# A change to a kernel

A Trainium2 kernel in raw Bass. Each change is traced through the code before it is run; then its result is given, and at the end why.

## The inputs

From the reference program:

~~~python
kernel_name = 'mk_seq_postln_d2_jaxref_r4_8dbd4f'
~~~

The reference program's inputs, by name, type and shape:

~~~text
L0_attn_u: float32 [1, 4096, 256]
L0_attn_W_in: float32 [1160, 256]
L0_attn_conv_w: float32 [640, 1, 4]
L0_attn_conv_b: float32 [640]
L0_attn_dt_bias: float32 [8]
L0_attn_A_log: float32 [8]
L0_attn_D: float32 [8]
L0_attn_norm_w: float32 [512]
L0_attn_W_out: float32 [256, 512]
L0_ffn_cn_w1: float32 [256, 256]
L0_ffn_cn_b1: float32 [256]
L0_ffn_cn_w2: float32 [256, 128]
L0_ffn_cn_b2: float32 [128]
L0_ffn_cn_w3: float32 [128, 64]
L0_ffn_cn_b3: float32 [64]
L0_ffn_cn_w4: float32 [64, 1]
L0_ffn_cn_b4: float32 [1]
L0_ffn_gc_w1: float32 [256, 128]
L0_ffn_gc_b1: float32 [128]
L0_ffn_gc_w2: float32 [128, 64]
L0_ffn_gc_b2: float32 [64]
L0_ffn_gc_w3: float32 [64, 1]
L0_ffn_gc_b3: float32 [1]
L0_ffn_adaptive_range: float32 [1]
L1_attn_w_in: float32 [512, 256]
L1_attn_b_in: float32 [512]
L1_attn_w_dt: float32 [256, 256]
L1_attn_b_dt: float32 [256]
L1_attn_A_log: float32 [256, 16]
L1_attn_w_B: float32 [16, 256]
L1_attn_b_B: float32 [16]
L1_attn_w_C: float32 [16, 256]
L1_attn_b_C: float32 [16]
L1_attn_D: float32 [256]
L1_attn_w_out: float32 [256, 256]
L1_attn_b_out: float32 [256]
L1_attn_gamma: float32 [256]
L1_attn_beta: float32 [256]
L1_ffn_ln_gamma: float32 [256]
L1_ffn_ln_beta: float32 [256]
L1_ffn_fc1_q: int32 [256, 1024]
L1_ffn_fc1_scales: float32 [2, 1024]
L1_ffn_fc1_bias: float32 [1024]
L1_ffn_fc2_q: int32 [1024, 256]
L1_ffn_fc2_scales: float32 [8, 256]
L1_ffn_fc2_bias: float32 [256]
~~~

## The kernel

This version passes the check below. Parts that the changes do not touch are left out, as marked.

~~~python
# ... lines 1 to 7 stand in the diff
ACT = mybir.ActivationFunctionType
P = 128
T, DM = 4096, 256
TB = 512
NB = T // TB
CH = 128
NC = TB // CH
KD = DM // P
DI, DS, NH, HD, TAPS = 512, 64, 8, 64, 4
NX = (DI + 2 * DS) // P
DIN = 2 * DI + 2 * DS + NH
NS = 16
# ... lines 20 to 22 left out
EPS = 1e-5
# ... lines 24 to 26 left out
           ("f_gamma", KD), ("f_beta", KD), ("f_b1", KF)]
EVERYWHERE = [("cn_b4", 1), ("gc_b3", 1), ("adaptive_range", 1), ("dt_bias", NH), ("A_log", NH), ("D", NH),
              ("c_gamma", DM), ("c_beta", DM), ("c_b_out", DM), ("f_b2", DM)]
PE, SA, VE, PO, SP = "pe", "act", "dve", "pool", "sp"
DMAS = 16
# ... lines 32 to 37 stand in the diff
    def __init__(self, top, name, build):
        self.name, self.sem, self.count, self.place = name, {}, {}, {}
        self.steps = [[], []]
        for parity in (0, 1):
            self.building = self.steps[parity]
            build(self, parity)
        for step in self.steps[0]:
            engine, label, n = step[0], step[1], step[4]
            if n:
                self.sem[label] = [top.sem(f"{name}_{label}{q}") for q in (0, 1)]
                self.place[label] = (None, n)
            else:
                if engine not in self.sem:
                    self.sem[engine] = top.sem(f"{name}_{engine}")
                self.count[engine] = self.count.get(engine, 0) + 1
                self.place[label] = (engine, self.count[engine])
        top.stages[name] = self
    def do(self, engine, label, work, *after, dmas=0, alone=False):
        self.building.append((engine, label, work, after, dmas, alone))
class Program:
    def __init__(self, nc, ctx):
        self.nc, self.ctx, self.stages = nc, ctx, {}
        self.apart = self.sem("apart")
    def sem(self, name):
        return self.ctx.enter_context(self.nc.semaphore(name))
    def level(self, stage, label, block):
        engine, at = stage.place[label]
        if engine is None:
            q = block.off % 2
            return stage.sem[label][q], DMAS * at, ((block.off - q) // 2 + 2) * DMAS * at
        n = stage.count[engine]
        return stage.sem[engine], 2 * n, (block.off + 2) * n + at
    def emit(self, me, eng, work, j, seen):
        for stage, block, step in work:
            engine, label, fn, after, n, alone = step
            waited = False
            if engine != me:
                continue
            for name in after:
                name, _, lag = name.partition("@")
                of, _, what = name.rpartition(".")
                of = self.stages[of] if of else stage
                then = Block(j, block.off + int(lag or 0))
                sem, a, c = self.level(of, what, then)
                if seen.get(sem.name, 0) >= c:
                    continue
                seen[sem.name] = c
                eng.wait_ge(sem, c if j is None else j * a + c)
                waited = j is not None
                if waited and me == SP:
                    eng.sem_inc(self.apart, 1)
            if waited and (me == PO or alone):
                eng.sem_inc(self.apart, 1)
            if n:
                done = fn(eng, block)
                done = done if isinstance(done, list) else [done]
                assert len(done) == n
                for d in done:
                    d.then_inc(stage.sem[label][block.off % 2], DMAS)
            else:
# ... lines 98 to 112 stand in the diff
            for label, (engine, n) in stage.place.items():
                if engine is None and me == SP:
                    for q in (0, 1):
                        eng.sem_inc(stage.sem[label][q], DMAS * n)
# ... lines 117 to 124 stand in the diff
            self.emit(me, eng, self.body(plan, None, t), None, seen)
        with eng.Fori(0, (NB - first) // 2) as j:
            seen = {}
            for t in (first, first + 1):
                self.emit(me, eng, self.body(plan, j, t), j, seen)
# ... lines 130 to 132 left out
def build(nc, d, out):
    with ExitStack() as ctx:
        top = Program(nc, ctx)
        def sb(name, shape, dt=F32, within=ctx):
            return within.enter_context(nc.sbuf_tensor(name, shape, dt))
        def psum(within, n):
            return [within.enter_context(nc.psum_tensor(f"{n}{i}", [P, 512], F32)) for i in range(8)]
        ident, upper, below, ones = (sb(n, [P, P]) for n in ("ident", "upper", "below", "ones"))
        mhalf, sign = sb("mhalf", [P, NC]), sb("sign", [P, 1])
        x1T = sb("x1T", [P, KD, T])
# ... lines 143 to 147 left out
        vec_at = {}
        for held, names in ((columns, COLUMNS), (everywhere, EVERYWHERE)):
            at = 0
# ... lines 151 to 159 left out
        ready = top.sem("ready")
        def rows(v):
            return v.rearrange("(k p) n -> p k n", p=P)
        c_sem, w_sem = top.sem("const"), top.sem("weights")
        with nc.Block() as block:
# ... lines 165 to 169 left out
            def _(e):
                for dst, src in early:
                    e.dma_start(dst[tuple(slice(None) for _ in dst.shape)], src).then_inc(w_sem, DMAS)
                e.wait_ge(w_sem, DMAS * len(early))
            @block.gpsimd
            def _(e):
                e.memset(ident[:, :], 0.0).then_inc(c_sem, 1)
                e.memset(upper[:, :], 1.0).then_inc(c_sem, 1)
                e.memset(below[:, :], 1.0).then_inc(c_sem, 1)
                e.memset(ones[:, :], 1.0).then_inc(c_sem, 1)
                e.memset(mhalf[:, :], -0.5).then_inc(c_sem, 1)
# ... lines 181 to 191 left out
            def _(e):
                e.wait_ge(w_sem, DMAS * len(early))
                e.tensor_copy(cw4[:, :], vec_at["cn_w4"][0:64, :].to_broadcast([64, P]))
                e.tensor_copy(gw3[:, :], vec_at["gc_w3"][0:64, :].to_broadcast([64, P]))
                e.tensor_scalar(hb4[:, :], cn_b4, 0.5, None, ALU.mult)
                e.tensor_scalar(hg3[:, :], gc_b3, 0.5, None, ALU.mult)
        def layer_norm(s, tag, src, dst, st, mv, ve, rs, src_ready, dst_free, on=VE):
# ... lines 199 to 205 left out
            s.do(PO, f"{tag}_rs", lambda e, b: e.tensor_tensor(rs[:, :], ve[:, :], mhalf[:, :], ALU.pow),
                 f"{tag}_ve", f"{tag}_n{NC - 1}@-1")
            for c in range(NC):
                s.do(VE, f"{tag}_n{c}",
                     lambda e, b, c=c: e.tensor_scalar(dst(c), src(c), mv[:, c, 0:1], rs[:, c:c + 1],
# ... lines 211 to 313 stand in the diff
                                                             dtb[:, :, :].rearrange("p c h -> p (c h)"), ALU.add), "dt", "spa@-1", "spr@-1")
                s.do(SA, "spa", lambda e, b: e.activation(sp_a[:, :], sp_x[:, :], ACT.Abs), "spx", "spy@-1")
                s.do(SA, "spy", lambda e, b: e.activation(sp_y[:, :], sp_a[:, :], ACT.Exp, scale=-1.0), "spa", "spe@-1")
                s.do(SA, "spl", lambda e, b: e.activation(sp_l[:, :], sp_y[:, :], ACT.Ln, bias=1.0), "spy", "sps@-1")
                s.do(VE, "spd", lambda e, b: e.tensor_scalar(sp_d[:, :], sp_y[:, :], 1.0, -1.0, ALU.add, ALU.add), "spy", "sps@-1")
                s.do(VE, "spr", lambda e, b: e.tensor_scalar(sp_r[:, :], sp_x[:, :], 0.0, None, ALU.max), "spx", "spt@-1")
# ... lines 320 to 440 stand in the diff
                block.vector(lambda e: top.run(VE, e, plan))
                block.gpsimd(lambda e: top.run(PO, e, plan))
                block.scalar(lambda e: top.run(SA, e, plan))
        with ExitStack() as pg:
            mean, g1, g2 = sb("mean", [P, KD], within=pg), sb("g1", [P, 1], within=pg), sb("g2", [64, 1], within=pg)
            gt, k0 = sb("gt", [P, 1], within=pg), sb("k0", [P, 1], within=pg)
            pb = psum(pg, "pg")
            gv, gp, ga = top.sem("gv"), top.sem("gp"), top.sem("ga")
            with nc.Block() as block:
                @block.vector
                def _(e):
                    for k in range(KD):
                        e.reduce_sum(mean[:, k:k + 1], x1T[:, k, :], mybir.AxisListType.X).then_inc(gv, 1)
                    e.tensor_scalar(slope[:, :], rng, 0.3, None, ALU.mult).then_inc(gv, 1)
                    e.wait_ge(gv, 3)
                    e.tensor_tensor(slope[:, :], slope[:, :], sign[:, :], ALU.mult).then_inc(gv, 1)
                    e.wait_ge(ga, 3)
                    e.tensor_scalar(k0[:, :], gt[:, :], 0.7, None, ALU.mult).then_inc(gv, 1)
                    e.wait_ge(gv, 5)
                    e.tensor_scalar(shift[:, :], k0[:, :], rng[:, 0:1], 0.1, ALU.mult, ALU.add).then_inc(gv, 1)
                    e.wait_ge(gv, 6)
                    e.tensor_tensor(k0[:, :], shift[:, :], sign[:, :], ALU.mult).then_inc(gv, 1)
# ... lines 463 to 465 left out
                def _(e):
                    e.wait_ge(gv, 2)
                    for k in range(KD):
                        i = e.matmul(pb[0][:, 0:1], gc_w1[:, k, :], mean[:, k:k + 1], start=(k == 0), stop=(k == KD - 1))
                    i.then_inc(gp, 1)
                    e.wait_ge(ga, 1)
                    e.matmul(pb[1][0:64, 0:1], gc_w2[:, :], g1[:, :], start=True, stop=True).then_inc(gp, 1)
                    e.wait_ge(ga, 2)
                    e.matmul(pb[2][:, 0:1], gw3[:, :], g2[:, :], start=True, stop=True).then_inc(gp, 1)
                @block.scalar
                def _(e):
                    e.wait_ge(gp, 1)
                    e.activation(g1[:, :], pb[0][:, 0:1], ACT.Gelu, bias=gc_b1[:, 0:1], scale=1.0 / T).then_inc(ga, 1)
                    e.wait_ge(gp, 2)
                    e.activation(g2[:, :], pb[1][0:64, 0:1], ACT.Gelu, bias=gc_b2[0:64, :]).then_inc(ga, 1)
                    e.wait_ge(gp, 3)
                    e.activation(gt[:, :], pb[2][:, 0:1], ACT.Tanh, bias=hg3[:, 0:1], scale=0.5).then_inc(ga, 1)
        with ExitStack() as pc:
# ... lines 484 to 492 left out
            ws = [(w_xz, rows(d["c_w_inT"])), (w_dt, rows(d["c_w_dtT"])), (w_o, rows(d["c_w_outT"]))]
            with ExitStack() as pq:
# ... lines 495 to 498 left out
                with nc.Block() as block:
                    @block.sync
                    def _(e):
# ... lines 502 to 518 left out
                    def _(e):
                        e.memset(sel[:, :, :], 0.0).then_inc(aa, 1)
                        for g in range(3):
                            e.wait_ge(aa, g + 1)
                            e.affine_select(out=sel[:, :, :], in_=sel[:, :, :], compare_op=ALU.not_equal, fill=1.0,
                                            base=-2 * NS * g, pattern=[[-1, 2 * NS], [0, P]], channel_multiplier=1).then_inc(aa, 1)
                    @block.scalar
                    def _(e):
                        e.wait_ge(pv, 1)
                        e.activation(A[:, :, :].rearrange("p k n -> p (k n)"), vec_at["c_A_log"], ACT.Exp).then_inc(pv, 1)
                    @block.vector
                    def _(e):
# ... lines 531 to 583 left out
                        def mm(e, b, m=m, src=src):
                            for k in range(KD):
                                i = e.matmul(pb[m][:, :], cn_w1[:, k, m * P:(m + 1) * P], src(b, k), start=(k == 0), stop=(k == KD - 1))
                            return i
# ... lines 588 to 602 left out
                        s.do(VE, f"t{k}_{y}", lambda e, b, k=k, src=src: e.tensor_tensor(tw[:, k, :], cS[:, :], src(b, 1 - k), ALU.mult), f"cs{y}", last("add"))
# ... lines 604 to 618 left out
            def scan_in(s, q):
                def project(m, bank):
                    def mm(e, b):
                        for k in range(KD):
                            i = e.matmul(bank[:, :], w_xz[:, k, m * P:(m + 1) * P], x2T[:, k, :], start=(k == 0), stop=(k == KD - 1))
                        return i
# ... lines 625 to 634 left out
                for m in range(KD):
                    def mm(e, b, m=m):
                        for k in range(KD):
                            i = e.matmul(pb[2][:, :], w_dt[:, k, m * P:(m + 1) * P], xc[:, k, :], start=(k == 0), stop=(k == KD - 1))
                        return i
# ... lines 640 to 652 left out
                s.do(VE, "ve", lambda e, b: e.tensor_tensor(vec(vd[:, :, :]), vec(va[:, :, :]), vec(vd[:, :, :]), ALU.subtract), "vd")
# ... lines 654 to 663 left out
            def scan_z(s, q):
                s.do(SA, "z", lambda e, b: e.activation(vec(zc[:, :, :]), vec(zc[:, :, :]), ACT.Silu), "scan_in.ze1")
            def core(s, q):
                for n in range(NS):
                    i2 = n % 2
                    two = lambda l, n=n: f"{l}{n - 2}" if n > 1 else f"{l}{NS - 2 + n}@-1"
# ... lines 670 to 684 left out
                    dst = acc if n == 0 else gv_[i2]
# ... lines 686 to 690 left out
            def scan_out(s, q):
# ... lines 692 to 694 left out
                s.do(VE, "gate", lambda e, b: e.tensor_tensor(vec(zc[:, :, :]), vec(acc[:, :, :]), vec(zc[:, :, :]), ALU.mult), "dx1", "dx0", "scan_z.z")
# ... lines 696 to 698 left out
                for c in range(NC):
                    def mm(e, b, c=c):
                        for k in range(KD):
                            i = e.matmul(pb[2][:, 0:DM], zc[:, k, c * CH:(c + 1) * CH], w_o[:, k, :], start=(k == 0), stop=(k == KD - 1))
                        return i
# ... lines 704 to 711 left out
            def ffn_in(s, q):
# ... lines 713 to 715 left out
            def ffn_up(s, q):
                for m in range(KF):
                    def mm(e, b, m=m):
                        for k in range(KD):
                            i = e.matmul(pb[3][:, :], w1[:, k, m * P:(m + 1) * P], nT[:, k, :], start=(k == 0), stop=(k == KD - 1))
                        return i
                    s.do(PE, f"u{m}", mm, f"ffn_in.fTe{NC - 1}", *([f"si{m - 1}"] if m else []))
                    s.do(SA, f"si{m}", lambda e, b, m=m: e.activation(f_h[:, m, :], pb[3][:, :], ACT.Silu, bias=b1[:, m:m + 1]), f"u{m}", "ffn_out.o3@-1")
            def ffn_out(s, q):
# ... lines 725 to 727 left out
                for c in range(NC):
                    def mm(e, b, c=c):
                        for k in range(KF):
                            i = e.matmul(pb[3][:, 0:DM], f_h[:, k, c * CH:(c + 1) * CH], w2[:, k, :], start=(k == 0), stop=(k == KF - 1))
                        return i
# ... lines 733 to 736 left out
                    out.rearrange("(n p) f -> p n f", p=P)[:, bass.ds(b.off * NC if b.j is None else b.j * (2 * NC) + b.off * NC, NC), :], x3b[:, :, :]),
                    f"l6_n{NC - 1}", dmas=1)
            xn = t("xn", [P, NC, DM])
            z_sem = top.sem("z_sem")
# ... lines 741 to 748 stand in the diff
                def sp(e):
                    top.run(SP, e, plan)
                    for q in (0, 1):
                        e.wait_ge(top.stages["ffn_out"].sem["store"][q], DMAS * (NB // 2 + 1))
# ... lines 753 to 793 left out
~~~

## The check

Each version is built for the chip and then run in the instruction-level simulator with its race detector on. The run must end, and the outputs must be finite and agree with the reference within bounds. A version can fail by a data race, a semaphore race, a deadlock, NaN or inf, wrong values, a read of memory that it has not written, or a refusal by the build. The simulator fills memory that was never written with NaN and refuses most reads of bytes that still belong to an earlier tile.

## Change 1, to the kernel above

~~~diff
--- before.py
+++ after.py
@@ -1,7 +1,9 @@
 import concourse.bass as bass
 from concourse import mybir
 from contextlib import ExitStack
+from math import ceil
 F32 = mybir.dt.float32
+F32R = mybir.dt.float32r
 BF16 = mybir.dt.bfloat16
 I32 = mybir.dt.int32
 ALU = mybir.AluOpType
@@ -32,6 +34,8 @@
 class Block:
     def __init__(self, j, off):
         self.j, self.off = j, off
+    def chunk(self):
+        return self.off * NC if self.j is None else self.j * (2 * NC) + self.off * NC
     def token(self):
         return self.off * TB if self.j is None else self.j * (2 * TB) + self.off * TB
 class Stage:
@@ -98,15 +102,17 @@
                 fn(eng, block).then_inc(stage.sem[engine], 1)
     def body(self, plan, j, t):
         work = []
-        for name, lag, lo, hi in plan:
+        for name, lo, hi in plan:
             stage = self.stages[name]
-            if j is None and not 0 <= t - lag < NB:
-                continue
-            steps = stage.steps[(t - lag) % 2]
-            for n, step in enumerate(steps):
-                work.append((lo + (hi - lo) * n / len(steps), stage, Block(j, t - lag), step))
-        work.sort(key=lambda w: w[0])
-        return [w[1:] for w in work]
+            assert hi - lo <= 1
+            for n in range(len(stage.steps[0])):
+                at = lo + (hi - lo) * n / len(stage.steps[0])
+                block = t - int(at)
+                if j is None and not 0 <= block < NB:
+                    continue
+                work.append((at % 1, block, stage, Block(j, block), stage.steps[block % 2][n]))
+        work.sort(key=lambda w: w[:2])
+        return [w[2:] for w in work]
     def credit(self, me, eng, names):
         for name in names:
             stage = self.stages[name]
@@ -117,8 +123,8 @@
             if me in stage.count:
                 eng.sem_inc(stage.sem[me], 2 * stage.count[me])
     def run(self, me, eng, plan):
-        lag = max(p[1] for p in plan)
-        first = lag + lag % 2 if lag > 1 else 2
+        lag = max(ceil(hi) - 1 for _, _, hi in plan)
+        first = lag + lag % 2
         self.credit(me, eng, [p[0] for p in plan])
         seen = {}
         for t in range(first):
@@ -211,103 +217,108 @@
                                                        ALU.subtract, ALU.mult),
                      f"{tag}_rs", *dst_free)
         with ExitStack() as pa:
-            W_in = sb("W_in", [P, KD, DIN], within=pa)
-            W_out, W_raw = sb("W_out", [P, DI // P, DM], within=pa), sb("W_raw", [P, DI // P, DM], within=pa)
+            def a(name, shape, dt=F32):
+                return sb(name, shape, dt, within=pa)
+            def two(name, shape, dt=F32):
+                return [a(f"{name}{q}", shape, dt) for q in (0, 1)]
+            Wh, Wl = a("Wh", [P, KD, DIN], F32R), a("Wl", [P, KD, DIN], F32R)
+            W_out = a("W_out", [P, DI // P, DM])
             cw, cb = vec_at["conv_w"].rearrange("p (m j) -> p m j", m=NX), vec_at["conv_b"]
             nw, dtb1, D1 = vec_at["norm_w"], vec_at["dt_bias"], vec_at["D"]
-            dtb, negA, Dsk = (sb(n, [P, NC, NH], within=pa) for n in ("dtb", "negA", "Dsk"))
-            expA = sb("expA", [P, NH], within=pa)
-            uT = [sb(f"uT{q}", [P, KD, TB], within=pa) for q in (0, 1)]
-            u = [sb(f"u{q}", [P, NC, DM], within=pa) for q in (0, 1)]
-            raw = [sb(f"raw{q}", [P, NX, TB + TAPS - 1], within=pa) for q in (0, 1)]
-            con = sb("con", [P, NX, TB], within=pa)
-            xf = [sb(f"xf{q}", [P, NX, TB], within=pa) for q in (0, 1)]
-            Cf = [sb(f"Cf{q}", [DS, TB], within=pa) for q in (0, 1)]
-            zr = sb("zr", [P, NC, DI], within=pa)
-            zs = [sb(f"zs{q}", [P, NC, DI], within=pa) for q in (0, 1)]
-            sp_x, sp_a, sp_y, sp_l, sp_d, sp_r = (sb(n, [P, NC * NH], within=pa) for n in
-                                                  ("sp_x", "sp_a", "sp_y", "sp_l", "sp_d", "sp_r"))
-            dt = [sb(f"dt{q}", [P, NC, NH], within=pa) for q in (0, 1)]
-            dA = [sb(f"dA{q}", [P, NC, NH], within=pa) for q in (0, 1)]
-            dec = sb("dec", [P, 3, NC, NH], within=pa)
-            dAU, L, M = (sb(n, [P, NH, CH], within=pa) for n in ("dAU", "L", "M"))
-            xt, xs, xd, xD = (sb(n, [P, DI], within=pa) for n in ("xt", "xs", "xd", "xD"))
-            Bt, CB = sb("Bt", [P, DS], within=pa), sb("CB", [P, CH], within=pa)
-            S, Sd = sb("S", [DS, DI], within=pa), sb("Sd", [DS, DI], within=pa)
-            yo, y1, y2, sq = (sb(n, [P, DI], within=pa) for n in ("yo", "y1", "y2", "sq"))
-            yT = sb("yT", [P, DI // P, CH], within=pa)
-            ssq, rms = sb("ssq", [P, 1], within=pa), sb("rms", [P, 1], within=pa)
-            ssn = sb("ssn", [P, 1], within=pa)
-            r1 = sb("r1", [P, DM], within=pa)
-            x1 = sb("x1", [P, DM], within=pa)
-            st1, mv1, ve1, rs1 = sb("st1", [P, 6], within=pa), sb("mv1", [P, 2], within=pa), sb("ve1", [P, 1], within=pa), sb("rs1", [P, 1], within=pa)
+            dtb, negA = a("dtb", [P, NC, NH]), a("negA", [P, NC, NH])
+            expA = a("expA", [P, NH])
+            belowr = a("belowr", [P, P], F32R)
+            S, raw = a("S", [DS, DI]), a("raw", [P, NX, TB + TAPS - 1])
+            wa_sem, wa_act, wa_dve, wa_pool = (top.sem(n) for n in ("wa_sem", "wa_act", "wa_dve", "wa_pool"))
+            with ExitStack() as pw:
+                W_in, W_raw = sb("W_in", [P, KD, DIN], within=pw), sb("W_raw", [P, DI // P, DM], within=pw)
+                with nc.Block() as block:
+                    @block.sync
+                    def _(e):
+                        e.dma_start(W_in[:, :, :], rows(d["W_inT"])).then_inc(wa_sem, DMAS)
+                        e.dma_start(W_raw[:, :, :], rows(d["W_outT"])).then_inc(wa_sem, DMAS)
+                        e.wait_ge(wa_sem, 2 * DMAS)
+                    @block.scalar
+                    def _(e):
+                        e.preload_act_table_set("natural_log_exp_and_others")
+                        e.activation(expA[:, :], vec_at["A_log"], ACT.Exp).then_inc(wa_act, 1)
+                        e.wait_ge(wa_sem, 2 * DMAS)
+                        for k in range(KD):
+                            e.activation(Wh[:, k, :], W_in[:, k, :], ACT.Copy).then_inc(wa_act, 1)
+                    @block.vector
+                    def _(e):
+                        e.memset(S[:, :], 0.0)
+                        e.memset(raw[:, :, TB:TB + TAPS - 1], 0.0)
+                        e.tensor_copy(belowr[:, :], below[:, :])
+                        for c in range(NC):
+                            e.tensor_copy(dtb[:, c, :], dtb1)
+                        e.wait_ge(wa_act, 1)
+                        for c in range(NC):
+                            e.tensor_scalar(negA[:, c, :], expA[:, :], -1.0, None, ALU.mult)
+                        for k in range(KD):
+                            e.wait_ge(wa_act, 2 + k)
+                            e.tensor_tensor(Wl[:, k, :], W_in[:, k, :], Wh[:, k, :].bitcast(F32), ALU.subtract)
+                    @block.gpsimd
+                    def _(e):
+                        e.wait_ge(wa_sem, 2 * DMAS)
+                        for k in range(DI // P):
+                            e.tensor_scalar(W_out[:, k, :], W_raw[:, k, :], nw[:, k:k + 1], None, ALU.mult)
+            uT, u = a("uT", [P, KD, TB]), two("u", [P, NC, DM])
+            uh, ul = two("uh", [P, KD, TB], F32R), two("ul", [P, KD, TB], F32R)
+            xf, Cf, zs = two("xf", [P, NX, TB]), two("Cf", [DS, TB]), two("zs", [P, NC, DI])
+            sp_x, sp_a, sp_y, sp_l, sp_d, sp_r = (a(n, [P, NC * NH]) for n in ("sp_x", "sp_a", "sp_y", "sp_l", "sp_d", "sp_r"))
+            dt, dA = two("dt", [P, NC, NH]), two("dA", [P, NC, NH])
+            dAh, dAl = two("dAh", [P, NC, NH], F32R), two("dAl", [P, NC, NH], F32R)
+            dec = two("dec", [P, 3, NC, NH])
+            aUh, aUl = a("aUh", [P, NH, CH], F32R), a("aUl", [P, NH, CH], F32R)
+            L, M = a("L", [P, NH, CH]), a("M", [P, NH, CH])
+            xt, xs, xd, xD = a("xt", [P, DI]), two("xs", [P, DI]), two("xd", [P, DI]), two("xD", [P, DI])
+            Bt, CB = two("Bt", [P, DS]), a("CB", [P, CH])
+            Sd = a("Sd", [DS, DI])
+            yo, y1, y2, sq = a("yo", [P, DI]), a("y1", [P, DI]), a("y2", [P, DI]), a("sq", [P, DI])
+            yT = a("yT", [P, DI // P, CH])
+            ssq, ssn, rms = a("ssq", [P, 1]), a("ssn", [P, 1]), a("rms", [P, 1])
+            r1, x1 = two("r1", [P, DM]), two("x1", [P, DM])
+            st1, mv1, ve1, rs1 = two("st1", [P, 6]), two("mv1", [P, 2]), two("ve1", [P, 1]), two("rs1", [P, 1])
             pb = psum(pa, "pa")
-            wa = [(W_in, rows(d["W_inT"])), (W_raw, rows(d["W_outT"]))]
-            wa_sem, wa_act, wa_dve = top.sem("wa_sem"), top.sem("wa_act"), top.sem("wa_dve")
-            with nc.Block() as block:
-                @block.sync
-                def _(e):
-                    for dst, src in wa:
-                        e.dma_start(dst[tuple(slice(None) for _ in dst.shape)], src).then_inc(wa_sem, DMAS)
-                    e.wait_ge(wa_sem, DMAS * len(wa))
-                @block.scalar
-                def _(e):
-                    e.preload_act_table_set("natural_log_exp_and_others")
-                    e.wait_ge(wa_sem, DMAS * len(wa))
-                    e.activation(expA[:, :], vec_at["A_log"], ACT.Exp).then_inc(wa_act, 1)
-                @block.vector
-                def _(e):
-                    e.memset(S[:, :], 0.0)
-                    e.memset(raw[1][:, :, TB:TB + TAPS - 1], 0.0)
-                    e.wait_ge(wa_sem, DMAS * len(wa))
-                    for k in range(DI // P):
-                        e.tensor_scalar(W_out[:, k, :], W_raw[:, k, :], nw[:, k:k + 1], None, ALU.mult)
-                    for c in range(NC):
-                        e.tensor_copy(dtb[:, c, :], dtb1)
-                        e.tensor_copy(Dsk[:, c, :], D1)
-                    e.wait_ge(wa_act, 1)
-                    for c in range(NC):
-                        e.tensor_scalar(negA[:, c, :], expA[:, :], -1.0, None, ALU.mult)
             def loads(s, q):
                 s.do(SP, "uT", lambda e, b: e.dma_start(
-                    uT[q][:, :, :], d["uT"].rearrange("(k p) t -> p k t", p=P)[:, :, bass.ds(b.token(), TB)]),
-                    "proj.dt@-2", f"proj.z{NC - 1}@-2", dmas=1)
+                    uT[:, :, :], d["uT"].rearrange("(k p) t -> p k t", p=P)[:, :, bass.ds(b.token(), TB)]), "proj.ul@-1", dmas=1)
                 s.do(SP, "u", lambda e, b: e.dma_start(
-                    u[q][:, :, :], d["u"].rearrange("(n p) f -> p n f", p=P)[:, bass.ds(b.off * NC if b.j is None else b.j * (2 * NC) + b.off * NC, NC), :]),
-                    f"ssd.r{NC - 1}@-2", dmas=1)
+                    u[q][:, :, :], d["u"].rearrange("(n p) f -> p n f", p=P)[:, bass.ds(b.chunk(), NC), :]),
+                    f"tail.r{NC - 1}@-2", dmas=1)
+            def passes(e, out, pairs):
+                for n, (w, x) in enumerate(pairs):
+                    i = e.matmul(out, w, x, start=(n == 0), stop=(n == len(pairs) - 1))
+                return i
             def proj(s, q):
-                s.do(PO, "halo", lambda e, b: e.tensor_copy(raw[q][:, :, 0:TAPS - 1], raw[1 - q][:, :, TB:TB + TAPS - 1]),
-                     f"ev{NX - 1}@-1", f"t{NX - 1}_0@-2")
+                s.do(VE, "uh", lambda e, b: e.tensor_copy(uh[q][:, :, :], uT[:, :, :]), "loads.uT", "dt@-2")
+                s.do(PO, "ul", lambda e, b: e.tensor_tensor(ul[q][:, :, :], uT[:, :, :], uh[q][:, :, :].bitcast(F32), ALU.subtract), "uh", "dt@-2")
                 for m in range(NX):
-                    def mm(e, b, m=m):
-                        for k in range(KD):
-                            i = e.matmul(pb[m % 2][:, :], W_in[:, k, DI + m * P:DI + (m + 1) * P], uT[q][:, k, :],
-                                         start=(k == 0), stop=(k == KD - 1))
-                        return i
-                    free = [f"c{m - 2}"] if m > 1 else ["spx@-1" if m == (NX + NC) % 2 else f"zc{NC - 1}@-1"]
-                    s.do(PE, f"x{m}", mm, "loads.uT", *free)
-                    s.do(SA, f"ev{m}", lambda e, b, m=m: e.activation(raw[q][:, m, TAPS - 1:TB + TAPS - 1], pb[m % 2][:, :], ACT.Copy),
-                         f"x{m}", f"t{m}_0@-2", "halo@-1")
-                    s.do(SA, f"c{m}", lambda e, b, m=m: e.activation(con[:, m, :], pb[m % 2][:, :], ACT.Identity, bias=cb[:, m:m + 1],
-                                                                     scale=cw[:, m, TAPS - 1:TAPS]), f"x{m}", f"act.x{m}@-1")
+                    ws = slice(DI + m * P, DI + (m + 1) * P)
+                    free = f"c{m - 2}" if m > 1 else "spx@-1" if m == (NX + NC) % 2 else f"zc{NC - 1}@-1"
+                    s.do(PE, f"x{m}", lambda e, b, m=m, ws=ws: passes(e, pb[m % 2][:, :], [
+                        (w[:, k, ws], x[:, k, :]) for w, x in ((Wh, uh[q]), (Wl, uh[q]), (Wh, ul[q])) for k in range(KD)]), "uh", "ul", free)
+                    s.do(PO, f"halo{m}", lambda e, b, m=m: e.tensor_copy(raw[:, m, 0:TAPS - 1], raw[:, m, TB:TB + TAPS - 1]), f"t{m}_0@-1")
+                    s.do(SA, f"ev{m}", lambda e, b, m=m: e.activation(raw[:, m, TAPS - 1:TB + TAPS - 1], pb[m % 2][:, :], ACT.Copy),
+                         f"x{m}", f"halo{m}")
+                    s.do(SA, f"c{m}", lambda e, b, m=m: e.activation(xf[q][:, m, :], pb[m % 2][:, :], ACT.Identity, bias=cb[:, m:m + 1],
+                                                                     scale=cw[:, m, TAPS - 1:TAPS]), f"x{m}", f"pre.xt{NC - 1}@-2", f"pre.cb{NC - 1}@-2", "act.C@-2")
                     for j in range(TAPS - 2, -1, -1):
                         s.do(VE, f"t{m}_{j}", lambda e, b, m=m, j=j: e.scalar_tensor_tensor(
-                            con[:, m, :], raw[q][:, m, j:j + TB], cw[:, m, j:j + 1], con[:, m, :], ALU.mult, ALU.add),
-                            f"c{m}", f"t{m}_{j + 1}" if j < TAPS - 2 else f"ev{m}", "halo")
-                for c in range(NC):
-                    def mm(e, b, c=c):
-                        for k in range(KD):
-                            i = e.matmul(pb[(NX + c) % 2][:, :], uT[q][:, k, c * CH:(c + 1) * CH], W_in[:, k, 0:DI],
-                                         start=(k == 0), stop=(k == KD - 1))
-                        return i
-                    s.do(PE, f"z{c}", mm, f"zc{c - 2}" if c > 1 else f"c{NX - 2 + c}")
-                    s.do(SA, f"zc{c}", lambda e, b, c=c: e.activation(zr[:, c, :], pb[(NX + c) % 2][:, :], ACT.Copy),
-                         f"z{c}", f"act.z{c}@-1")
+                            xf[q][:, m, :], raw[:, m, j:j + TB], cw[:, m, j:j + 1], xf[q][:, m, :], ALU.mult, ALU.add),
+                            f"c{m}", f"t{m}_{j + 1}" if j < TAPS - 2 else f"ev{m}")
+                for c in range(NC):
+                    cs = slice(c * CH, (c + 1) * CH)
+                    s.do(PE, f"z{c}", lambda e, b, c=c, cs=cs: passes(e, pb[(NX + c) % 2][:, :], [
+                        (x[:, k, cs], w[:, k, 0:DI]) for w, x in ((Wh, uh[q]), (Wl, uh[q]), (Wh, ul[q])) for k in range(KD)]),
+                        f"zc{c - 2}" if c > 1 else f"c{NX - 2 + c}")
+                    s.do(SA, f"zc{c}", lambda e, b, c=c: e.activation(zs[q][:, c, :], pb[(NX + c) % 2][:, :], ACT.Copy),
+                         f"z{c}", f"post.gate{c}@-2")
                 def dt_mm(e, b):
                     for c in range(NC):
-                        for k in range(KD):
-                            i = e.matmul(pb[(NX + NC) % 2][:, c * NH:(c + 1) * NH], uT[q][:, k, c * CH:(c + 1) * CH],
-                                         W_in[:, k, DIN - NH:DIN], start=(k == 0), stop=(k == KD - 1))
+                        i = passes(e, pb[(NX + NC) % 2][:, c * NH:(c + 1) * NH], [
+                            (x[:, k, c * CH:(c + 1) * CH], w[:, k, DIN - NH:DIN]) for w, x in ((Wh, uh[q]), (Wl, uh[q]), (Wh, ul[q])) for k in range(KD)])
                     return i
                 s.do(PE, "dt", dt_mm, f"zc{NC - 2}")
                 s.do(VE, "spx", lambda e, b: e.tensor_tensor(sp_x[:, :], pb[(NX + NC) % 2][:, 0:NC * NH],
@@ -320,121 +331,125 @@
                 s.do(VE, "spe", lambda e, b: e.tensor_tensor(sp_d[:, :], sp_y[:, :], sp_d[:, :], ALU.subtract), "spd")
                 s.do(VE, "sps", lambda e, b: e.tensor_tensor(sp_d[:, :], sp_l[:, :], sp_d[:, :], ALU.add), "spl", "spe")
                 s.do(VE, "spt", lambda e, b: e.tensor_tensor(dt[q][:, :, :].rearrange("p c h -> p (c h)"), sp_r[:, :],
-                                                             sp_d[:, :], ALU.add), "sps", "spr", f"ssd.xs{NC - 1}@-2", "spA@-2")
-                s.do(VE, "spA", lambda e, b: e.tensor_tensor(dA[q][:, :, :], dt[q][:, :, :], negA[:, :, :], ALU.mult),
-                     "spt", f"ssd.au{NC - 1}@-2", "ssd.sums@-2")
+                                                             sp_d[:, :], ALU.add), "sps", "spr", f"pre.xs{NC - 1}@-2", "spA@-2")
+                s.do(VE, "spA", lambda e, b: e.tensor_tensor(dA[q][:, :, :], dt[q][:, :, :], negA[:, :, :], ALU.mult), "spt", "pre.sums@-2")
+                s.do(VE, "dAh", lambda e, b: e.tensor_copy(dAh[q][:, :, :], dA[q][:, :, :]), "spA", f"pre.auh{NC - 1}@-2")
+                s.do(VE, "dAl", lambda e, b: e.tensor_tensor(dAl[q][:, :, :], dA[q][:, :, :], dAh[q][:, :, :].bitcast(F32), ALU.subtract),
+                     "dAh", f"pre.aul{NC - 1}@-2")
             def act(s, q):
                 for m in range(NX - 1, -1, -1):
-                    s.do(SA, f"x{m}", lambda e, b, m=m: e.activation(xf[q][:, m, :], con[:, m, :], ACT.Silu),
-                         f"proj.t{m}_0", f"ssd.xt{NC - 1}@-2", f"ssd.bt{NC - 1}@-2", f"ssd.cb{NC - 1}@-2", "C@-2")
+                    s.do(SA, f"x{m}", lambda e, b, m=m: e.activation(xf[q][:, m, :], xf[q][:, m, :], ACT.Silu), f"proj.t{m}_0")
                     if m == NX - 1:
                         s.do(SP, "C", lambda e, b: e.dma_start(Cf[q][:, :], xf[q][DS:2 * DS, NX - 1, :]), f"x{NX - 1}",
-                             f"ssd.off{NC - 1}@-2", f"ssd.cb{NC - 1}@-2", dmas=1)
-                for c in range(NC):
-                    s.do(SA, f"z{c}", lambda e, b, c=c: e.activation(zs[q][:, c, :], zr[:, c, :], ACT.Silu),
-                         f"proj.zc{c}", f"ssd.gate{c}@-2")
-            def ssd(s, q):
-                def heads(x):
-                    return x.rearrange("p (h f) -> p h f", h=NH)
-                def by_head(v, n, parts=P):
-                    return v.rearrange("p (h o) -> p h o", o=1).to_broadcast([parts, NH, n])
+                             f"post.off{NC - 1}@-2", f"pre.cb{NC - 1}@-2", dmas=1)
+                for c in range(NC):
+                    s.do(SA, f"z{c}", lambda e, b, c=c: e.activation(zs[q][:, c, :], zs[q][:, c, :], ACT.Silu), f"proj.zc{c}")
+            def heads(x):
+                return x.rearrange("p (h f) -> p h f", h=NH)
+            def by_head(v, n, parts=P):
+                return v.rearrange("p (h o) -> p h o", o=1).to_broadcast([parts, NH, n])
+            def prev(name, c, back=1):
+                return f"{name}{c - back}" if c >= back else f"{name}{c - back + NC}@-1"
+            def pre(s, q):
                 def sums(e, b):
                     v = dA[q][:, :, :].rearrange("p c h -> p (c h)")
                     for n, w in enumerate((below, upper, ones)):
                         i = e.matmul(pb[3][:, 256 + n * NC * NH:256 + (n + 1) * NC * NH], w[:, :], v, start=True, stop=True)
                     return i
-                s.do(PE, "sums", sums, "proj.spA", f"o{KD - 1}_{NC - 1}@-1")
-                s.do(SA, "dec", lambda e, b: e.activation(dec[:, :, :, :].rearrange("p a c h -> p (a c h)"),
+                s.do(PE, "sums", sums, "proj.spA", f"cbm{NC - 1}@-1")
+                s.do(SA, "dec", lambda e, b: e.activation(dec[q][:, :, :, :].rearrange("p a c h -> p (a c h)"),
                                                           pb[3][:, 256:256 + 3 * NC * NH], ACT.Exp),
-                     "sums", f"Sd{NC - 1}@-1", f"yo{NC - 1}@-1", f"xd{NC - 1}@-1")
-                prev = lambda n, c: f"{n}{c - 1}" if c else f"{n}{NC - 1}@-1"
-                for c in range(NC):
-                    cs = slice(c * CH, (c + 1) * CH)
+                     "sums", f"post.Sd{NC - 1}@-2", f"post.yo{NC - 1}@-2", f"xd{NC - 1}@-2")
+                upper_all = upper[:, :].rearrange("p (o l) -> p o l", o=1).to_broadcast([P, NH, CH])
+                for c in range(NC):
+                    cs, r = slice(c * CH, (c + 1) * CH), c % 2
+                    for part, src, dst in (("auh", dAh, aUh), ("aul", dAl, aUl)):
+                        s.do(PO, f"{part}{c}", lambda e, b, c=c, src=src, dst=dst: e.tensor_tensor(
+                            dst[:, :, :], by_head(src[q][:, c, :].bitcast(F32), CH), upper_all, ALU.mult), "proj.dAl", prev("seg1_", c))
                     def tx(e, b, cs=cs):
                         for m in range(NX - 1):
-                            i = e.transpose(pb[7][:, m * P:(m + 1) * P], xf[q][:, m, cs], ident[:, :])
-                        return i
-                    s.do(PE, f"xt{c}", tx, "act.x0", prev("r", c))
-                    s.do(PE, f"bt{c}", lambda e, b, cs=cs: e.transpose(pb[2][:, 0:P], xf[q][:, NX - 1, cs], ident[:, :]),
-                         f"act.x{NX - 1}", prev("cbm", c))
-                    s.do(PE, f"cb{c}", lambda e, b, cs=cs: e.matmul(pb[2][:, P:2 * P], xf[q][0:DS, NX - 1, cs], Cf[q][:, cs],
-                                                                    start=True, stop=True), "act.C", prev("cbm", c))
-                    s.do(SA, f"btc{c}", lambda e, b: e.activation(Bt[:, :], pb[2][:, 0:DS], ACT.Copy), f"cb{c}", prev("new", c))
-                    s.do(VE, f"cbm{c}", lambda e, b: e.tensor_tensor(CB[:, :], pb[2][:, P:2 * P], upper[:, :], ALU.mult),
+                            i = e.transpose(pb[2][:, m * P:(m + 1) * P], xf[q][:, m, cs], ident[:, :])
+                        return i
+                    s.do(PE, f"xt{c}", tx, "act.x0", prev("xtc", c))
+                    s.do(SA, f"xtc{c}", lambda e, b: e.activation(xt[:, :], pb[2][:, :], ACT.Copy), f"xt{c}", prev("xs", c), prev("xD", c))
+                    s.do(PE, f"bt{c}", lambda e, b, cs=cs: e.transpose(pb[3][:, 0:P], xf[q][:, NX - 1, cs], ident[:, :]),
+                         f"act.x{NX - 1}", prev("cbm", c), "dec")
+                    s.do(PE, f"cb{c}", lambda e, b, cs=cs: e.matmul(pb[3][:, P:2 * P], xf[q][0:DS, NX - 1, cs], Cf[q][:, cs],
+                                                                    start=True, stop=True), "act.C")
+                    s.do(SA, f"btc{c}", lambda e, b, r=r: e.activation(Bt[r][:, :], pb[3][:, 0:DS], ACT.Copy), f"cb{c}", "post." + prev("new", c, 2))
+                    s.do(VE, f"cbm{c}", lambda e, b: e.tensor_tensor(CB[:, :], pb[3][:, P:2 * P], upper[:, :], ALU.mult),
                          f"btc{c}", prev("M", c))
-                    s.do(SA, f"xtc{c}", lambda e, b: e.activation(xt[:, :], pb[7][:, :], ACT.Copy), f"xt{c}", prev("xs", c), prev("xD", c))
-                    s.do(PO, f"au{c}", lambda e, b, c=c: e.tensor_tensor(
-                        dAU[:, :, :], by_head(dA[q][:, c, :], CH),
-                        upper[:, :].rearrange("p (o l) -> p o l", o=1).to_broadcast([P, NH, CH]), ALU.mult),
-                        "proj.spA", prev("seg1_", c))
-                    s.do(PO, f"xs{c}", lambda e, b, c=c: e.tensor_tensor(heads(xs[:, :]), heads(xt[:, :]), by_head(dt[q][:, c, :], HD), ALU.mult),
-                         f"xtc{c}", prev("diag", c), prev("xd", c))
-                    s.do(PO, f"xd{c}", lambda e, b, c=c: e.tensor_tensor(heads(xd[:, :]), heads(xs[:, :]), by_head(dec[:, 0, c, :], HD), ALU.mult),
-                         f"xs{c}", "dec", prev("new", c))
-                    s.do(PO, f"xD{c}", lambda e, b, c=c: e.tensor_tensor(heads(xD[:, :]), heads(xt[:, :]), by_head(Dsk[:, c, :], HD), ALU.mult),
-                         f"xtc{c}", prev("y1_", c))
+                    s.do(PO, f"xs{c}", lambda e, b, c=c, r=r: e.tensor_tensor(heads(xs[r][:, :]), heads(xt[:, :]), by_head(dt[q][:, c, :], HD), ALU.mult),
+                         f"xtc{c}", "post." + prev("diag", c, 2), prev("xd", c, 2))
+                    s.do(PO, f"xd{c}", lambda e, b, c=c, r=r: e.tensor_tensor(heads(xd[r][:, :]), heads(xs[r][:, :]), by_head(dec[q][:, 0, c, :], HD), ALU.mult),
+                         f"xs{c}", "dec", "post." + prev("new", c, 2))
+                    s.do(PO, f"xD{c}", lambda e, b, c=c, r=r: e.tensor_tensor(heads(xD[r][:, :]), heads(xt[:, :]), by_head(D1, HD), ALU.mult),
+                         f"xtc{c}", "post." + prev("y1_", c, 2))
                     for g in (0, 1):
-                        s.do(PE, f"seg{g}_{c}", lambda e, b, g=g: e.matmul(
-                            pb[4 + g][:, :], below[:, :], dAU[:, 4 * g:4 * g + 4, :].rearrange("p h l -> p (h l)"), start=True, stop=True),
-                            f"au{c}", prev(f"L{g}_", c))
-                        s.do(SA, f"L{g}_{c}", lambda e, b, g=g: e.activation(
-                            L[:, 4 * g:4 * g + 4, :].rearrange("p h l -> p (h l)"), pb[4 + g][:, :], ACT.Exp),
-                            f"seg{g}_{c}", prev("M", c))
+                        hs = slice(g * NH // 2, (g + 1) * NH // 2)
+                        s.do(PE, f"seg{g}_{c}", lambda e, b, g=g, hs=hs: passes(e, pb[4 + g][:, :], [
+                            (belowr[:, :], x[:, hs, :].rearrange("p h l -> p (h l)")) for x in (aUh, aUl)]), f"auh{c}", f"aul{c}", prev(f"L{g}_", c))
+                        s.do(SA, f"L{g}_{c}", lambda e, b, g=g, hs=hs: e.activation(
+                            L[:, hs, :].rearrange("p h l -> p (h l)"), pb[4 + g][:, :], ACT.Exp), f"seg{g}_{c}", prev("M", c))
                     s.do(VE, f"M{c}", lambda e, b: e.tensor_tensor(
                         M[:, :, :], L[:, :, :], CB[:, :].rearrange("p (o l) -> p o l", o=1).to_broadcast([P, NH, CH]), ALU.mult),
-                        f"L1_{c}", f"cbm{c}", prev("diag", c))
+                        f"L1_{c}", f"cbm{c}", "post." + prev("diag", c))
+            def post(s, q):
+                for c in range(NC):
+                    cs, r = slice(c * CH, (c + 1) * CH), c % 2
                     s.do(PE, f"off{c}", lambda e, b, cs=cs: e.matmul(pb[6][:, :], Cf[q][:, cs], S[:, :], start=True, stop=True),
                          "act.C", prev("S", c), prev("y1a", c))
-                    s.do(VE, f"yo{c}", lambda e, b, c=c: e.tensor_tensor(heads(yo[:, :]), heads(pb[6][:, :]), by_head(dec[:, 1, c, :], HD), ALU.mult),
-                         f"off{c}", "dec", prev("y1_", c))
-                    def diag(e, b):
+                    s.do(PE, f"new{c}", lambda e, b, r=r: e.matmul(pb[7][0:DS, :], Bt[r][:, :], xd[r][:, :], start=True, stop=True),
+                         f"pre.btc{c}", f"pre.xd{c}", "tail." + prev("o", c))
+                    s.do(VE, f"yo{c}", lambda e, b, c=c: e.tensor_tensor(heads(yo[:, :]), heads(pb[6][:, :]), by_head(dec[q][:, 1, c, :], HD), ALU.mult),
+                         f"off{c}", "pre.dec", prev("y1_", c))
+                    def diag(e, b, r=r):
                         for h in range(NH):
-                            i = e.matmul(pb[6][:, h * HD:(h + 1) * HD], M[:, h, :], xs[:, h * HD:(h + 1) * HD], start=True, stop=True)
-                        return i
-                    s.do(PE, f"diag{c}", diag, f"M{c}", f"xs{c}", f"yo{c}")
-                    s.do(PE, f"new{c}", lambda e, b: e.matmul(pb[3][0:DS, 0:512] if False else pb[7][0:DS, :], Bt[:, :], xd[:, :], start=True, stop=True),
-                         f"btc{c}", f"xd{c}", f"xtc{c}")
-                    s.do(VE, f"Sd{c}", lambda e, b, c=c: e.tensor_tensor(heads(Sd[:, :]), heads(S[:, :]), by_head(dec[0:DS, 2, c, :], HD, DS), ALU.mult),
-                         "dec", prev("S", c))
+                            i = e.matmul(pb[6][:, h * HD:(h + 1) * HD], M[:, h, :], xs[r][:, h * HD:(h + 1) * HD], start=True, stop=True)
+                        return i
+                    s.do(PE, f"diag{c}", diag, f"pre.M{c}", f"pre.xs{c}", f"yo{c}")
+                    s.do(VE, f"Sd{c}", lambda e, b, c=c: e.tensor_tensor(heads(Sd[:, :]), heads(S[:, :]), by_head(dec[q][0:DS, 2, c, :], HD, DS), ALU.mult),
+                         "pre.dec", prev("S", c))
                     s.do(VE, f"S{c}", lambda e, b: e.tensor_tensor(S[:, :], Sd[:, :], pb[7][0:DS, :], ALU.add), f"Sd{c}", f"new{c}", f"off{c}")
-                    s.do(PO, f"y1_{c}", lambda e, b: e.tensor_tensor(y1[:, :], yo[:, :], xD[:, :], ALU.add), f"yo{c}", f"xD{c}", prev("y1a", c))
-                    s.do(VE, f"y1a{c}", lambda e, b: e.tensor_tensor(y2[:, :], y1[:, :], pb[6][:, :], ALU.add), f"y1_{c}", f"diag{c}", prev("tyT", c), prev("gate", c))
+                    s.do(PO, f"y1_{c}", lambda e, b, r=r: e.tensor_tensor(y1[:, :], yo[:, :], xD[r][:, :], ALU.add), f"yo{c}", f"pre.xD{c}", prev("y1a", c))
+                    s.do(VE, f"y1a{c}", lambda e, b: e.tensor_tensor(y2[:, :], y1[:, :], pb[6][:, :], ALU.add), f"y1_{c}", f"diag{c}", prev("tyT", c), prev("sq", c))
                     s.do(VE, f"gate{c}", lambda e, b, c=c: e.tensor_tensor(y2[:, :], y2[:, :], zs[q][:, c, :], ALU.mult), f"y1a{c}", f"act.z{c}")
-                    s.do(SA, f"sq{c}", lambda e, b: e.activation(sq[:, :], y2[:, :], ACT.Square, accum_out=ssq[:, :]), f"gate{c}", prev("ssn", c))
                     def ty(e, b):
                         for m in range(DI // P):
                             i = e.transpose(pb[7][:, m * P:(m + 1) * P], y2[:, m * P:(m + 1) * P], ident[:, :])
                         return i
                     s.do(PE, f"tyT{c}", ty, f"gate{c}", f"S{c}")
-                    s.do(SA, f"yT{c}", lambda e, b: e.activation(yT[:, :, :].rearrange("p k l -> p (k l)"), pb[7][:, :], ACT.Copy), f"tyT{c}", prev("op", c))
+                    s.do(SA, f"yT{c}", lambda e, b: e.activation(yT[:, :, :].rearrange("p k l -> p (k l)"), pb[7][:, :], ACT.Copy),
+                         f"tyT{c}", "tail." + prev("op", c))
+                    s.do(SA, f"sq{c}", lambda e, b: e.activation(sq[:, :], y2[:, :], ACT.Square, accum_out=ssq[:, :]), f"gate{c}", prev("ssn", c), prev("sq", c))
                     s.do(VE, f"ssn{c}", lambda e, b: e.tensor_scalar(ssn[:, :], ssq[:, :], 1.0 / DI, EPS, ALU.mult, ALU.add), f"sq{c}", prev("rms", c))
-                    s.do(PO, f"rms{c}", lambda e, b: e.tensor_tensor(rms[:, :], ssn[:, :], mhalf[:, 0:1], ALU.pow), f"ssn{c}", prev("r", c))
+                    s.do(PO, f"rms{c}", lambda e, b: e.tensor_tensor(rms[:, :], ssn[:, :], mhalf[:, 0:1], ALU.pow), f"ssn{c}", "tail." + prev("r", c))
+            def tail(s, q):
+                for c in range(NC):
+                    r = c % 2
                     def op(e, b):
                         for k in range(DI // P):
                             i = e.matmul(pb[7][:, 0:DM], yT[:, k, :], W_out[:, k, :], start=(k == 0), stop=(k == DI // P - 1))
                         return i
-                    s.do(PE, f"op{c}", op, f"yT{c}")
-                    s.do(VE, f"r{c}", lambda e, b, c=c: e.scalar_tensor_tensor(r1[:, :], pb[7][:, 0:DM], rms[:, 0:1], u[q][:, c, :], ALU.mult, ALU.add),
-                         f"op{c}", f"rms{c}", "loads.u", prev("n", c))
-                    s.do(VE, f"st{c}", lambda e, b: e.bn_stats(st1[:, :], r1[:, :]), f"r{c}", prev("mv", c))
-                    s.do(VE, f"mv{c}", lambda e, b: e.bn_aggr(mv1[:, :], st1[:, :]), f"st{c}", prev("n", c), alone=True)
-                    s.do(VE, f"ve{c}", lambda e, b: e.tensor_scalar(ve1[:, :], mv1[:, 1:2], EPS, None, ALU.add), f"mv{c}", prev("rs", c))
-                    s.do(PO, f"rs{c}", lambda e, b: e.tensor_tensor(rs1[:, :], ve1[:, :], mhalf[:, 0:1], ALU.pow), f"ve{c}", prev("n", c))
-                    s.do(VE, f"n{c}", lambda e, b: e.tensor_scalar(x1[:, :], r1[:, :], mv1[:, 0:1], rs1[:, 0:1], ALU.subtract, ALU.mult),
-                         f"rs{c}", prev("tx", c))
-                    def tx1(e, b):
-                        for k in range(KD):
-                            i = e.transpose(pb[3][:, k * P:(k + 1) * P], x1[:, k * P:(k + 1) * P], ident[:, :])
-                        return i
-                    s.do(PE, f"tx{c}", tx1, f"n{c}", prev("o1_", c), "dec")
-                    for k in range(KD):
-                        s.do(SA, f"o{k}_{c}", lambda e, b, k=k, c=c: e.activation(
-                            x1T[:, k, bass.ds(b.token() + c * CH, CH)], pb[3][:, k * P:(k + 1) * P], ACT.Copy), f"tx{c}")
-            Stage(top, "loads", loads)
-            Stage(top, "proj", proj)
-            Stage(top, "act", act)
-            Stage(top, "ssd", ssd)
-            plan = [("loads", 0, 0, 0.1), ("proj", 1, 0, 0.8), ("ssd", 2, 0, 0.8), ("act", 1, 0.8, 1)]
+                    s.do(PE, f"op{c}", op, f"post.yT{c}")
+                    s.do(VE, f"r{c}", lambda e, b, c=c, r=r: e.scalar_tensor_tensor(r1[r][:, :], pb[7][:, 0:DM], rms[:, 0:1], u[q][:, c, :], ALU.mult, ALU.add),
+                         f"op{c}", f"post.rms{c}", "loads.u", prev("n", c, 2))
+                    s.do(VE, f"st{c}", lambda e, b, r=r: e.bn_stats(st1[r][:, :], r1[r][:, :]), f"r{c}", prev("mv", c, 2))
+                    s.do(VE, f"mv{c}", lambda e, b, r=r: e.bn_aggr(mv1[r][:, :], st1[r][:, :]), f"st{c}", prev("n", c, 2), alone=True)
+                    s.do(VE, f"ve{c}", lambda e, b, r=r: e.tensor_scalar(ve1[r][:, :], mv1[r][:, 1:2], EPS, None, ALU.add), f"mv{c}", prev("rs", c, 2))
+                    s.do(PO, f"rs{c}", lambda e, b, r=r: e.tensor_tensor(rs1[r][:, :], ve1[r][:, :], mhalf[:, 0:1], ALU.pow), f"ve{c}", prev("n", c, 2))
+                    s.do(VE, f"n{c}", lambda e, b, r=r: e.tensor_scalar(x1[r][:, :], r1[r][:, :], mv1[r][:, 0:1], rs1[r][:, 0:1], ALU.subtract, ALU.mult),
+                         f"rs{c}", prev("tx", c, 2))
+                    def tx1(e, b, r=r):
+                        for k in range(KD):
+                            i = e.transpose(pb[7][:, k * P:(k + 1) * P], x1[r][:, k * P:(k + 1) * P], ident[:, :])
+                        return i
+                    s.do(PE, f"tx{c}", tx1, f"n{c}")
+                    s.do(SA, f"o{c}", lambda e, b, c=c: e.activation(
+                        x1T[:, :, bass.ds(b.token() + c * CH, CH)], pb[7][:, 0:DM].rearrange("p (k t) -> p k t", k=KD), ACT.Copy), f"tx{c}")
+            for name, fn in (("loads", loads), ("proj", proj), ("act", act), ("pre", pre), ("post", post), ("tail", tail)):
+                Stage(top, name, fn)
+            plan = [("loads", 0, 0.1), ("proj", 1, 1.9), ("act", 2, 2 + 1e-6), ("pre", 2.05, 3), ("post", 2.3, 3.25), ("tail", 2.5, 3.45)]
             with nc.Block() as block:
                 block.sync(lambda e: top.run(SP, e, plan))
                 block.tensor(lambda e: top.run(PE, e, plan))
@@ -741,8 +756,8 @@
             for name, fn in (("couple", couple), ("couple_norm", couple_norm), ("scan_in", scan_in), ("scan_z", scan_z), ("core", core),
                              ("scan_out", scan_out), ("ffn_in", ffn_in), ("ffn_up", ffn_up), ("ffn_out", ffn_out)):
                 Stage(top, name, fn)
-            plan = [("couple", 0, 0, 0.1), ("couple_norm", 0, 0.1, 0.2), ("scan_in", 0, 0.2, 0.3), ("scan_z", 0, 0.3, 0.31),
-                    ("core", 0, 0.31, 0.6), ("scan_out", 0, 0.6, 0.7), ("ffn_in", 0, 0.7, 0.8), ("ffn_up", 0, 0.8, 0.9), ("ffn_out", 0, 0.9, 1)]
+            plan = [("couple", 0, 0.1), ("couple_norm", 0.1, 0.2), ("scan_in", 0.2, 0.3), ("scan_z", 0.3, 0.31),
+                    ("core", 0.31, 0.6), ("scan_out", 0.6, 0.7), ("ffn_in", 0.7, 0.8), ("ffn_up", 0.8, 0.9), ("ffn_out", 0.9, 1)]
             with nc.Block() as block:
                 block.vector(lambda e: e.memset(h0[:, :, :], 0.0))
             with nc.Block() as block:
~~~

### Trace

1. Hunks in order.
- Header: adds `ceil` and `F32R`.
- `Block.chunk()`: new, the same expression the old DMA spelled out.
- `Program.body`: plan entries become `(name, lo, hi)`; the block is `t - int(at)`; the sort key is `(at % 1, block)`.
- `run`: `lag` comes from `ceil(hi) - 1`, and `first` is recomputed.
- Weight preparation: `Wh`, `Wl`, `belowr`, a single `raw`, temporaries in `pw`, and a new semaphore `wa_pool`.
- `proj`: three-pass fp32r products from `uh`, `ul`; `halo{m}`; convolution in place in `xf[q]`, with z in `zs[q]`.
- `act`: in place. `ssd` splits into `pre` (banks 2, 3, 4, 5), `post` (6, 7) and `tail` (7).
- Plans: `proj` 1 to 1.9, `pre` 2.05 to 3, `post` 2.3 to 3.25, `tail` 2.5 to 3.45. The second plan loses its lag column.

2. Weight preparation. Does vector read `Wh` too early? `expA` gives `wa_act` 1, and the two `Wh` copies give 2 and 3. Vector waits `2 + k`, so k=0 waits 2 and k=1 waits 3. Scalar waited `2 * DMAS` before those copies, so `W_in` has also landed. Pool has its own wait before `W_raw`. `wa_pool` is never used, which is harmless. `expA` drops its DMA wait, but `A_log` belongs to the early load, whose semaphore sync waited on in an earlier block. These readings close.

3. Space. In bytes per partition, the old large `pa` tensors come to about 151 KB: `W_in` 9280, two weight tensors 8192, `uT` 8192, `u` 8192, `raw` 20600, `con` 10240, `xf` 20480, `zr` and `zs` 24576, and the rest. The new set comes to about 156 KB: `Wh` and `Wl` 18560, `W_out` 4096, `raw` 10300, `uh` and `ul` 16384, `xf` 20480, `zs` 16384, `xs`/`xd`/`xD` 12288, and the rest. Growth is a few KB. The full total depends on omitted allocations, so no finding rests on it.

4. fp32r operands. `uh`, `ul`, `Wh`, `Wl`, `dAh`, `dAl`, `aUh`, `aUl` and `belowr` are each written as F32R tiles by scalar, vector or Pool, in SBUF only. Both operands of each product are F32R: `(Wh, uh)`, `(Wl, uh)`, `(Wh, ul)`, and `belowr` with `aUh`/`aUl`. Outputs are at most 512 columns. The Trainium skill does not say more about limits on this type in a matmul, and no refusal is visible.

5. `raw` with one copy. Does `halo{m}` read the tail before it is overwritten? `halo{m}` waits `t{m}_0@-1`, the last reader of the old row, and `ev{m}` waits `halo{m}` before it writes columns 3 to 514. The tail is zeroed by a memset before the first block. This closes. `xf[q]` is rewritten by `c{m}` after `pre.xt3@-2`, `pre.cb3@-2` and `act.C@-2`, which also closes.

6. Placement arithmetic. `post` has per chunk: off, new, yo, diag, Sd, S, y1_, y1a, gate, tyT, yT, sq, ssn, rms. That is 14 steps, 56 for NC = 4, so step n sits at 2.3 + 0.95·n/56. `tail` has op, r, st, mv, ve, rs, n, tx, o: 9 steps, 36 in all, at 2.5 + 0.95·n/36. Each chunk advances 0.2375 in both.

7. Bank 7 is passed through new, S, tyT, yT, op, r, tx, o in turn. The guard is `"tail." + prev("o", c)` on `new{c}`. For c=0 that is `tail.o3@-1`. For c=1 it is `tail.o0` of the same block, since `prev` returns `f"{name}{c - back}"` when `c >= back`.

8. Does PE issue what `o0` needs before it reaches `new1`? `new1` is step 15: 2.3 + 0.95·15/56 = 2.5545. `op0` is tail step 0: 2.5, which is earlier. `tx0` is tail step 7: 2.5 + 0.95·7/36 = 2.6847, which is later. Both integers are 2, so both are emitted in iteration t for block t − 2, with keys .5545 and .6847. PE's instruction order is therefore `op0`, `new1`, then `tx0`.

9. Semaphore values. `ceil(3.45) - 1` is 3 and `first` is 4, so the first case is prologue t=2, block 0. `tail` has four scalar steps per block (`o0` to `o3`). Credit gives 2·4 = 8. `level` for `o0` of block 0 returns (0 + 2)·4 + 1 = 9. `new0` needs `o3` of block −1: (−1 + 2)·4 + 4 = 8, met by credit. `new1` makes PE execute `wait_ge` for 9.

10. Who raises it to 9? Only the scalar step `o0`, which waits `tx{c}`, here `tx0`. `tx0` is a PE transpose emitted after `new1` on the same PE stream. Could PE pass the wait? The Trainium skill's TensorE page allows only LDWEIGHTS to be pulled ahead; matmuls start in program order, and a transpose is a matmul. The `wait_ge` stands in PE's stream before `new1`, so `tx0` is never reached.

11. Could `seen` suppress that wait? `seen` for the tail's scalar semaphore holds at most 8, set by `new0`, and 8 ≥ 9 is false. The other PE users of this semaphore are later `new` steps. The wait is emitted. Could the modulo sort move `tx0` into an earlier iteration? Its `int(at)` is 2, equal to `new1`'s, so no.

12. Later chunks repeat it: `new2` is at 2.792, while `tx1` is at 2.922. The gap is the same 0.13 for chunks 1 to 3, so the schedule is inconsistent throughout the block. The stage offset between `post` and `tail` (0.2) leaves `tx` of chunk c after `new` of chunk c + 1.

13. Could another failure come first? Until t=2, block 0 reaches `new1` through steps whose waits are printed: `off0`, `new0`, `yo0`, `diag0`, `S0`, `tyT0`, `yT0`, `op0`. Each consumer waits on its producer. `off1`, just before `new1`, waits `S0` and `y1a0`, which do not depend on `tx0`. `pre` steps before it need only `post` work at earlier keys, such as `M1` on `diag0`. No earlier race was found.

14. Forecast: the circular wait, PE held at `new1` for `tail.o0` while `tail.o0` needs PE's later `tx0`, holds on every schedule at the first block of `post`. A builder refusal on fp32r detail is the remaining alternative, with nothing printed to support it. The run should not end.

Verdict before the run: it deadlocks (chance of passing: 3 in 100).

### Result

The version deadlocked.

~~~text
DeadlockException: Deadlock detected!
simulate(): machine quiescent with 30 timeline(s) still parked — deadlock:
  core 0 I-175: parked on SemWait { wait: SyncWait { sync_type: semaphore, id: 128, ant_name: Some("tail_dve"), wait_mode: sem_ge_imm, wait_value: Some(56), wait_reg: None }, receive_overhead_ns: 0 }
  core 0 I-2261: parked on SemWait { wait: SyncWait { sync_type: semaphore, id: 123, ant_name: Some("post_pe"), wait_mode: sem_ge_imm, wait_value: Some(38), wait_reg: None }, receive_overhead_ns: 7 }
  core 0 I-3656: parked on SemWait { wait: SyncWait { sync_type: semaphore, id: 120, ant_name: Some("pre_act"), wait_mode: sem_ge_imm, wait_value: Some(44), wait_reg: None }, receive_overhead_ns: 8 }
  core 0 I-4410: parked on SemWait { wait: SyncWait { sync_type: semaphore, id: 119, ant_name: Some("pre_pe"), wait_mode: sem_ge_imm, wait_value: Some(54), wait_reg: None }, receive_overhead_ns: 4 }
  core 0 I-475: parked on SemWait { wait: SyncWait { sync_type: semaphore, id: 130, ant_name: Some("tail_act"), wait_mode: sem_ge_imm, wait_value: Some(9), wait_reg: None }, receive_overhead_ns: 29 }
[cut]
~~~

## Trying a fix

Trace steps 8 to 10 found it: `tail_act` 9 is `tail.o0`, awaited by PE at `new1` ahead of `tx0`. `tail_dve` 56 is separate: SP's `u` of block 2 awaits block 0's `tail.r3`, ahead of `C` of block 1, which PE's `cb0` needs before `op3` of block 0.

~~~diff
--- before.py
+++ after.py
@@ -369,10 +369,10 @@
                     def tx(e, b, cs=cs):
                         for m in range(NX - 1):
-                            i = e.transpose(pb[2][:, m * P:(m + 1) * P], xf[q][:, m, cs], ident[:, :])
-                        return i
-                    s.do(PE, f"xt{c}", tx, "act.x0", prev("xtc", c))
-                    s.do(SA, f"xtc{c}", lambda e, b: e.activation(xt[:, :], pb[2][:, :], ACT.Copy), f"xt{c}", prev("xs", c), prev("xD", c))
+                            i = e.transpose(pb[3][:, m * P:(m + 1) * P], xf[q][:, m, cs], ident[:, :])
+                        return i
+                    s.do(PE, f"xt{c}", tx, "act.x0", prev("cbm", c), "dec")
+                    s.do(SA, f"xtc{c}", lambda e, b: e.activation(xt[:, :], pb[3][:, :], ACT.Copy), f"xt{c}", prev("xs", c), prev("xD", c))
                     s.do(PE, f"bt{c}", lambda e, b, cs=cs: e.transpose(pb[3][:, 0:P], xf[q][:, NX - 1, cs], ident[:, :]),
-                         f"act.x{NX - 1}", prev("cbm", c), "dec")
+                         f"act.x{NX - 1}", f"xtc{c}")
                     s.do(PE, f"cb{c}", lambda e, b, cs=cs: e.matmul(pb[3][:, P:2 * P], xf[q][0:DS, NX - 1, cs], Cf[q][:, cs],
                                                                     start=True, stop=True), "act.C")
@@ -401,5 +401,5 @@
                          "act.C", prev("S", c), prev("y1a", c))
                     s.do(PE, f"new{c}", lambda e, b, r=r: e.matmul(pb[7][0:DS, :], Bt[r][:, :], xd[r][:, :], start=True, stop=True),
-                         f"pre.btc{c}", f"pre.xd{c}", "tail." + prev("o", c))
+                         f"pre.btc{c}", f"pre.xd{c}", "tail." + prev("r", c))
                     s.do(VE, f"yo{c}", lambda e, b, c=c: e.tensor_tensor(heads(yo[:, :]), heads(pb[6][:, :]), by_head(dec[q][:, 1, c, :], HD), ALU.mult),
                          f"off{c}", "pre.dec", prev("y1_", c))
@@ -443,12 +443,12 @@
                     def tx1(e, b, r=r):
                         for k in range(KD):
-                            i = e.transpose(pb[7][:, k * P:(k + 1) * P], x1[r][:, k * P:(k + 1) * P], ident[:, :])
-                        return i
-                    s.do(PE, f"tx{c}", tx1, f"n{c}")
+                            i = e.transpose(pb[2][:, k * P:(k + 1) * P], x1[r][:, k * P:(k + 1) * P], ident[:, :])
+                        return i
+                    s.do(PE, f"tx{c}", tx1, f"n{c}", prev("o", c))
                     s.do(SA, f"o{c}", lambda e, b, c=c: e.activation(
-                        x1T[:, :, bass.ds(b.token() + c * CH, CH)], pb[7][:, 0:DM].rearrange("p (k t) -> p k t", k=KD), ACT.Copy), f"tx{c}")
+                        x1T[:, :, bass.ds(b.token() + c * CH, CH)], pb[2][:, 0:DM].rearrange("p (k t) -> p k t", k=KD), ACT.Copy), f"tx{c}")
             for name, fn in (("loads", loads), ("proj", proj), ("act", act), ("pre", pre), ("post", post), ("tail", tail)):
                 Stage(top, name, fn)
-            plan = [("loads", 0, 0.1), ("proj", 1, 1.9), ("act", 2, 2 + 1e-6), ("pre", 2.05, 3), ("post", 2.3, 3.25), ("tail", 2.5, 3.45)]
+            plan = [("loads", 0.8, 1.8), ("proj", 1, 1.9), ("act", 2, 2 + 1e-6), ("pre", 2.05, 3), ("post", 2.3, 3.25), ("tail", 2.5, 3.45)]
             with nc.Block() as block:
                 block.sync(lambda e: top.run(SP, e, plan))
~~~

`pre` uses bank 3 serially, freeing bank 2 for `tx`/`o`. `new1` at 2.5545 now waits `r0` at 2.5264. Loads put `uT` at 0.8, before `uh` at 1, and `u` at 1.3, after `r3@-2` at 1.239 and before `r0` at 2.526. No space is added, and the other printed waits follow their producers' keys. The remaining risks are the untested fp32r details, a race the deadlock hid, and the left-out epilogue; the pass is more likely than not. Chance of passing: 77 in 100.

The patched version passed the check.

The pass confirms that the patched version ends with right values and no race in the simulator, the left-out epilogue included; it was not run on a chip. It cures both cycles. It gives up some overlap inside `pre`: `xt` now waits for `cbm` and `dec`, and `bt` for `xtc`, on one bank. Neither the bank move nor the later loads was tested alone.

## Why change 1 failed

The rule, from the code: each engine executes its waits in sorted order, so a release must not need a later step of the waiting engine. Before the change bank 7's whole use, and `tx`, stood in one list, `ssd`, and `new{c}` did not wait for `o`. The change moved `tx` from bank 3 to bank 7 and made `new{c}` wait for the previous `o`, and splitting the list put `new` of the next chunk ahead of the `tx` which that `o` needs.

A second cycle lay behind the first, on the queue of SP. SP issues in order too, so a load held back for a buffer also holds back every later transfer. Counted from block b's own iteration, the `u` load of block b stands at 0.05 and `act.C` of block b - 1 at 1, while the `tail.r3` of block b - 2 that the load awaits comes at about 1.239. In that iteration PE meets `cb0` of block b - 1 at key 0.151, before `op3` of block b - 2 at 0.2125. Before the change `ssd` ended at 0.8 with lag 2, before the next block's `ssd` could need its `C`.

A chip would hang too: the semaphore waits themselves are unsatisfiable.

The trace in hindsight. The forecast of the trace was right. Steps 8 to 10 decided it: 2.5545 against 2.6847, credit 8 against a wait for 9, and PE unable to pass its own wait. Step 12's 2.792 and 2.922 hold as well. Step 2 rested on left-out lines for "`A_log` belongs to the early load". Step 4's doubt about F32R operands is settled for build and simulator, since the patched version keeps them. No step traced SP's queue, so the cycle through the `u` load was missed; the patched version places that load at 1.3.

To carry over. When stages are interleaved by fractional positions, compute the position of each wait and of every same-engine step its release depends on, across blocks and on the DMA-issuing queue too; a release that needs a later step of the waiting engine, directly or through other engines, is a deadlock.
